# Broadcasting the selected tables' ids to all partitions by DMA, as int16 through DRAM, for the later selection steps, with three stage buffers instead of four

A Trainium2 kernel in raw Bass, reviewed for correctness before it was run.

## The reference

~~~python
import numpy as np
import jax
import jax.numpy as jnp
def _softmax(x, axis=-1):
    return jax.nn.softmax(x, axis=axis)
def _gelu(x):
    return jax.nn.gelu(x, approximate=True)
def _silu(x):
    return jax.nn.silu(x)
def _sigmoid(x):
    return jax.nn.sigmoid(x)
def _layernorm(x, axis=-1, eps=1e-05):
    m = jnp.mean(x, axis=axis, keepdims=True)
    v = jnp.var(x, axis=axis, keepdims=True)
    return (x - m) / jnp.sqrt(v + eps)
def _scatter_add(tgt, idx, src, axis=0):
    return tgt.at[idx].add(src)
def _segment_sum(src, seg, n):
    return jax.ops.segment_sum(src, seg, n)
kernel_name = 'mk_dlrm_tower_d1_rec_r8_6b3d88'
def setup_inputs(seed: int=0):
    np.random.seed(seed)
    _w = jnp.asarray
    def _rec_inputs():
        import jax
        import jax.numpy as jnp
        _tk = jax.random.key(seed)
        ids = jnp.stack([jax.random.randint(jax.random.fold_in(_tk, 200 + f), (512,), 0, v, jnp.int32) for f, v in enumerate([125000, 1000, 12500, 1250, 1250, 1000, 1000, 1000, 1250, 1250, 1250, 1000, 1000, 12500, 1000, 1000, 1250, 1250, 12500, 12500, 12500, 12500, 1000, 1000, 1000, 1000])], axis=1)
        tbl_0 = 0.05 * jax.random.normal(jax.random.fold_in(_tk, 500 + 0), (125000, 128), jnp.float32)
        tbl_1 = 0.05 * jax.random.normal(jax.random.fold_in(_tk, 500 + 1), (1000, 128), jnp.float32)
        tbl_2 = 0.05 * jax.random.normal(jax.random.fold_in(_tk, 500 + 2), (12500, 128), jnp.float32)
        tbl_3 = 0.05 * jax.random.normal(jax.random.fold_in(_tk, 500 + 3), (1250, 128), jnp.float32)
        tbl_4 = 0.05 * jax.random.normal(jax.random.fold_in(_tk, 500 + 4), (1250, 128), jnp.float32)
        tbl_5 = 0.05 * jax.random.normal(jax.random.fold_in(_tk, 500 + 5), (1000, 128), jnp.float32)
        tbl_6 = 0.05 * jax.random.normal(jax.random.fold_in(_tk, 500 + 6), (1000, 128), jnp.float32)
        tbl_7 = 0.05 * jax.random.normal(jax.random.fold_in(_tk, 500 + 7), (1000, 128), jnp.float32)
        tbl_8 = 0.05 * jax.random.normal(jax.random.fold_in(_tk, 500 + 8), (1250, 128), jnp.float32)
        tbl_9 = 0.05 * jax.random.normal(jax.random.fold_in(_tk, 500 + 9), (1250, 128), jnp.float32)
        tbl_10 = 0.05 * jax.random.normal(jax.random.fold_in(_tk, 500 + 10), (1250, 128), jnp.float32)
        tbl_11 = 0.05 * jax.random.normal(jax.random.fold_in(_tk, 500 + 11), (1000, 128), jnp.float32)
        tbl_12 = 0.05 * jax.random.normal(jax.random.fold_in(_tk, 500 + 12), (1000, 128), jnp.float32)
        tbl_13 = 0.05 * jax.random.normal(jax.random.fold_in(_tk, 500 + 13), (12500, 128), jnp.float32)
        tbl_14 = 0.05 * jax.random.normal(jax.random.fold_in(_tk, 500 + 14), (1000, 128), jnp.float32)
        tbl_15 = 0.05 * jax.random.normal(jax.random.fold_in(_tk, 500 + 15), (1000, 128), jnp.float32)
        tbl_16 = 0.05 * jax.random.normal(jax.random.fold_in(_tk, 500 + 16), (1250, 128), jnp.float32)
        tbl_17 = 0.05 * jax.random.normal(jax.random.fold_in(_tk, 500 + 17), (1250, 128), jnp.float32)
        tbl_18 = 0.05 * jax.random.normal(jax.random.fold_in(_tk, 500 + 18), (12500, 128), jnp.float32)
        tbl_19 = 0.05 * jax.random.normal(jax.random.fold_in(_tk, 500 + 19), (12500, 128), jnp.float32)
        tbl_20 = 0.05 * jax.random.normal(jax.random.fold_in(_tk, 500 + 20), (12500, 128), jnp.float32)
        tbl_21 = 0.05 * jax.random.normal(jax.random.fold_in(_tk, 500 + 21), (12500, 128), jnp.float32)
        tbl_22 = 0.05 * jax.random.normal(jax.random.fold_in(_tk, 500 + 22), (1000, 128), jnp.float32)
        tbl_23 = 0.05 * jax.random.normal(jax.random.fold_in(_tk, 500 + 23), (1000, 128), jnp.float32)
        tbl_24 = 0.05 * jax.random.normal(jax.random.fold_in(_tk, 500 + 24), (1000, 128), jnp.float32)
        tbl_25 = 0.05 * jax.random.normal(jax.random.fold_in(_tk, 500 + 25), (1000, 128), jnp.float32)
        _rk = jax.random.fold_in(_tk, 7)
        r_dense_features = 7.22013e-05 + 1.00017 * jax.random.normal(jax.random.fold_in(_rk, 101), (512, 128), jnp.float32)
        W_top1 = 0.0456912 * jax.random.normal(jax.random.fold_in(_tk, 801), (479, 512), jnp.float32)
        W_top2 = 0.0441942 * jax.random.normal(jax.random.fold_in(_tk, 802), (512, 256), jnp.float32)
        W_top3 = 0.0625 * jax.random.normal(jax.random.fold_in(_tk, 803), (256, 1), jnp.float32)
        b_top1 = jnp.zeros((512,), jnp.float32)
        b_top2 = jnp.zeros((256,), jnp.float32)
        return (r_dense_features, ids, tbl_0, tbl_1, tbl_2, tbl_3, tbl_4, tbl_5, tbl_6, tbl_7, tbl_8, tbl_9, tbl_10, tbl_11, tbl_12, tbl_13, tbl_14, tbl_15, tbl_16, tbl_17, tbl_18, tbl_19, tbl_20, tbl_21, tbl_22, tbl_23, tbl_24, tbl_25, W_top1, b_top1, W_top2, b_top2, W_top3)
    r_dense_features, ids, tbl_0, tbl_1, tbl_2, tbl_3, tbl_4, tbl_5, tbl_6, tbl_7, tbl_8, tbl_9, tbl_10, tbl_11, tbl_12, tbl_13, tbl_14, tbl_15, tbl_16, tbl_17, tbl_18, tbl_19, tbl_20, tbl_21, tbl_22, tbl_23, tbl_24, tbl_25, W_top1, b_top1, W_top2, b_top2, W_top3 = _rec_inputs()
    def _L0_rec_setup():
        import jax, jax.numpy as jnp
        import numpy as np
        FEATURE_NUM = 27
        key = jax.random.key(seed)
        k1, k2 = jax.random.split(key)
        B, N, D = (8192, FEATURE_NUM - 1, 128)
        dense_features = jax.random.normal(k1, (B, D), dtype=jnp.float32)
        sparse_features = jax.random.normal(k2, (B, N, D), dtype=jnp.float32)
        return {'dense_features': dense_features, 'sparse_features': sparse_features}
    _L0_rec_all = _L0_rec_setup()
    _L0_rec_in = {k: v for k, v in _L0_rec_all.items() if k in ()}
    del _L0_rec_all
    return {'r_dense_features': r_dense_features, 'ids': ids, 'tbl_0': tbl_0, 'tbl_1': tbl_1, 'tbl_2': tbl_2, 'tbl_3': tbl_3, 'tbl_4': tbl_4, 'tbl_5': tbl_5, 'tbl_6': tbl_6, 'tbl_7': tbl_7, 'tbl_8': tbl_8, 'tbl_9': tbl_9, 'tbl_10': tbl_10, 'tbl_11': tbl_11, 'tbl_12': tbl_12, 'tbl_13': tbl_13, 'tbl_14': tbl_14, 'tbl_15': tbl_15, 'tbl_16': tbl_16, 'tbl_17': tbl_17, 'tbl_18': tbl_18, 'tbl_19': tbl_19, 'tbl_20': tbl_20, 'tbl_21': tbl_21, 'tbl_22': tbl_22, 'tbl_23': tbl_23, 'tbl_24': tbl_24, 'tbl_25': tbl_25, 'W_top1': W_top1, 'b_top1': b_top1, 'W_top2': W_top2, 'b_top2': b_top2, 'W_top3': W_top3}
def reference(r_dense_features, ids, tbl_0, tbl_1, tbl_2, tbl_3, tbl_4, tbl_5, tbl_6, tbl_7, tbl_8, tbl_9, tbl_10, tbl_11, tbl_12, tbl_13, tbl_14, tbl_15, tbl_16, tbl_17, tbl_18, tbl_19, tbl_20, tbl_21, tbl_22, tbl_23, tbl_24, tbl_25, W_top1, b_top1, W_top2, b_top2, W_top3):
    import jax
    import jax.numpy as jnp
    def _L0_rec_ref(dense_features, sparse_features):
        import jax, jax.numpy as jnp
        import numpy as np
        FEATURE_NUM = 27
        combined = jnp.concatenate([dense_features[:, None, :], sparse_features], axis=1)
        interactions = jnp.einsum('bfd,bgd->bfg', combined, combined)
        iu, ju = jnp.triu_indices(FEATURE_NUM, k=1)
        return interactions[:, iu, ju]
    e = jnp.stack([tbl_0[ids[:, 0]], tbl_1[ids[:, 1]], tbl_2[ids[:, 2]], tbl_3[ids[:, 3]], tbl_4[ids[:, 4]], tbl_5[ids[:, 5]], tbl_6[ids[:, 6]], tbl_7[ids[:, 7]], tbl_8[ids[:, 8]], tbl_9[ids[:, 9]], tbl_10[ids[:, 10]], tbl_11[ids[:, 11]], tbl_12[ids[:, 12]], tbl_13[ids[:, 13]], tbl_14[ids[:, 14]], tbl_15[ids[:, 15]], tbl_16[ids[:, 16]], tbl_17[ids[:, 17]], tbl_18[ids[:, 18]], tbl_19[ids[:, 19]], tbl_20[ids[:, 20]], tbl_21[ids[:, 21]], tbl_22[ids[:, 22]], tbl_23[ids[:, 23]], tbl_24[ids[:, 24]], tbl_25[ids[:, 25]]], axis=1)
    z = _L0_rec_ref(r_dense_features, e)
    z = z.reshape(z.shape[0], -1)
    h = jnp.concatenate([z, r_dense_features], axis=1)
    h = jnp.maximum(h @ W_top1 + b_top1, 0.0)
    h = jnp.maximum(h @ W_top2 + b_top2, 0.0)
    y = h @ W_top3
    return y
_drawn_inputs = setup_inputs
def setup_inputs(seed=0):
    import zlib
    import numpy as np
    out = dict(_drawn_inputs(seed))
    spreads = {'b_top1': (0.0, 0.1), 'b_top2': (0.0, 0.1)}
    factors = {}
    for name, (base, spread) in spreads.items():
        noise = np.random.default_rng([zlib.crc32(name.encode()), seed]).standard_normal(out[name].shape)
        drawn = base * np.exp(spread * noise) if base else spread * noise
        out[name] = jnp.asarray(drawn.astype(out[name].dtype))
    for name, factor in factors.items():
        out[name] = (out[name] * factor).astype(out[name].dtype)
    return out
~~~

## The kernel before

This version passed the check below.

Parts that the change does not touch are left out, as marked.

~~~python
import concourse.bass as bass
from concourse import mybir
from contextlib import ExitStack
N_TABLES = 26
CHUNKS = 8
SELECTED = 12
def dlrm_tower_kernel(nc, ids, ids_rows, dense, sel_tables, tables, second, w1, w2, b2, w3, out):
    f32, f32r, i32 = mybir.dt.float32, mybir.dt.float32r, mybir.dt.int32
    ACT, ALU = mybir.ActivationFunctionType, mybir.AluOpType
    P = 128
    T = ids.shape[1]
    S = len(sel_tables)
    F = S + 1 + len(tables)
    M = len(tables)
    RP = sel_tables[0].shape[0] // CHUNKS
    R = F // 2
    Q = 4
    SLOT = 32
    SB = P // Q
    U = 4
    HB = SB // U
    NS = R + 1
    NK = -(-NS // Q)
    NG = -(-M // Q)
    H1, H2 = w1.shape[2], w2.shape[2]
    C1 = H1 // P
    HH, CH = H1 // 2, C1 // 2
    BP = T * P
    TB = 4
    HT = 4
    RB = 2
    GB = 3
    WS = 2
    WARM = 12
    WV = -(-(NK + 1) // WS)
    LEAD = RP - RP % 16
    table_parts = [slice(0, LEAD), slice(LEAD, RP)]
    steps = [(0,)] + [(1,)] * (1 - S % 2) + [(i, i + 1) for i in range(2 - S % 2, S, 2)]
    NSTEP = len(steps)
    last_single = 1 - S % 2
    def step_of(i):
        return [n for n in range(NSTEP) if i in steps[n]][0]
    def group(q):
        return range(Q * q, min(Q * q + Q, M))
    def moved(t):
        return (t, "moved", None)
    groups = [(t, q) for t in (0, 1) for q in range(NG)]
    AFTER = [max(0, min(n - 1, NG)) for n in range(NSTEP + 1)]
    turns = groups + [moved(0)]
# ... lines 50 to 52 left out
    def turns_after(n):
        return turns[AFTER[n]:AFTER[n + 1]]
    bank_of = [4 + n % 2 if n < AFTER[-1] else 3 + (n - AFTER[-1] + 1) % 3 for n in range(len(turns))]
    def user_before(n):
        return max([m for m in range(n) if bank_of[m] == bank_of[n]], default=None)
    def by_act(n):
        return n < AFTER[-1] or (turns[n][-1] is not None and turns[n][1] % 2 == 0)
    def act_turns(n):
        return len([m for m in range(n) if by_act(m)])
    def dve_turns(n):
        return n - act_turns(n)
    def loads(i):
        return sum(len(table_parts) if n < S else 1 for n in range(i % TB, i + 1, TB))
    def piece(i):
        return slice(WS * (i - S), min(WS * (i - S + 1), NK + 1))
    def by_dve(n, c):
        return (CHUNKS - 1) * n + c + 1
    def used(n, c):
        return CHUNKS * n + c + 1
    with ExitStack() as ctx:
        def sb(name, shape, dt=f32):
            return ctx.enter_context(nc.sbuf_tensor(name, shape, dt))
        def sem(name):
            return ctx.enter_context(nc.semaphore(name))
        ids_sb = sb("ids_sb", [P, T, M], i32)
        ids_i = sb("ids_i", [S, BP], i32)
        ids_f = sb("ids_f", [S, BP], f32r)
        ident = sb("ident", [P, P])
        ident_r = sb("ident_r", [S, S], f32r)
        rows = sb("rows", [P, RB, M, P])
        feats = sb("feats", [P, T, SB, Q, SLOT])
        ids_bc = [sb(f"ids_bc{i}", [P, 2, BP]) for i in range(2)]
        tab_hi = [sb(f"tab_hi{i}", [P, CHUNKS, P], f32r) for i in range(HT)]
        tab_lo = [sb(f"tab_lo{i}", [P, CHUNKS, P], f32r) for i in range(HT)]
        onehots = sb("onehots", [P, CHUNKS, 2, BP], f32r)
        stage = [sb(f"stage{i}", [P, CHUNKS * P]) for i in range(TB)]
        distance = sb("distance", [P, 2, BP])
        row_of_i = sb("row_of_i", [RP, CHUNKS], i32)
        row_of = sb("row_of", [RP, CHUNKS])
        dense_sb = sb("dense_sb", [P, T, P])
        dense_hi = sb("dense_hi", [P, T, P], f32r)
        dense_lo = sb("dense_lo", [P, T, P], f32r)
        picked = [sb(f"picked{i}", [P, NK, Q, SB]) for i in range(2)]
        sampled = [ids_bc[i][:, 0, :].rearrange("p (k n) -> p k n", k=NK) for i in range(2)]
        pairs_hi = [sb(f"pairs_hi{i}", [P, NK, P], f32r) for i in range(2)]
        pairs_lo = [sb(f"pairs_lo{i}", [P, NK, P], f32r) for i in range(2)]
        spare = onehots[:].rearrange("p c e n -> p (c e n)")[:, 0:2 * (NK + 1) * H1]
        w1_hi, w1_lo = (spare.rearrange("p (v k n) -> p v k n", v=2, n=H1)[:, v] for v in (0, 1))
        w2_hi = sb("w2_hi", [P, C1, H2], f32r)
        w2_lo = sb("w2_lo", [P, C1, H2], f32r)
        w3_bc = sb("w3_bc", [P, H2])
        b2_sb = sb("b2_sb", [2, H2])
        b2_hi = sb("b2_hi", [2, H2], f32r)
# ... lines 106 to 115 left out
        second_of = sb("second_of", [P, NK, Q], i32)
        banks = ctx.enter_context(nc.psum_tensor("banks", [P, 8, H1], f32))
        l1_ps, l2_ps = banks[:, 6, :], banks[:, 7, :]
        l2_last = banks[:, 2, :]
        def bank(n, k):
            return banks[:, 2 * (n % 2) + k, :]
        def spread_bank(n):
            return 7 if n == 1 and len(steps[n]) == 1 else 6
        def tr_ps(n):
            return banks[:, bank_of[n], :].rearrange("p (c n) -> p c n", n=P)
        def gram_ps(u):
            return banks[:, u % GB, 0:HB * SLOT].rearrange("p (i g) -> p i g", g=SLOT)
        def l1_half(e):
            return l1_ps[:, 0:HH] if e == 0 else banks[:, 1, 0:HH]
        def tab_part(i, part):
            return (tab_lo if part else tab_hi)[i % HT][0:RP, :, :]
        def onehot(n, c):
            at = slice(0, 2) if len(steps[n]) == 2 else slice(n, n + 1)
            return onehots[0:RP, c, at, :]
        def ids_of(n):
            return ids_bc[n % 2][:, 0:len(steps[n]), :]
        ids_loaded = sem("ids_loaded")
        ids_rows_loaded = sem("ids_rows_loaded")
        ids_float = sem("ids_float")
        ident_r_ready = sem("ident_r_ready")
        ids_spread = sem("ids_spread")
        ids_copied = sem("ids_copied")
        small_loaded = sem("small_loaded")
        dense_loaded = sem("dense_loaded")
        second_loaded = sem("second_loaded")
        stage_loaded = [sem(f"stage_loaded{i}") for i in range(TB)]
        gathered = [[sem(f"gathered{t}_{q}") for q in range(NG)] for t in range(T)]
        half_loaded = sem("half_loaded")
        half_hi_ready = sem("half_hi_ready")
        row_numbers = sem("row_numbers")
        hi_ready = sem("hi_ready")
        lo_ready = sem("lo_ready")
        onehot_by_dve = sem("onehot_by_dve")
        distance_ready = sem("distance_ready")
        onehot_by_act = sem("onehot_by_act")
        onehot_used = sem("onehot_used")
        selected_copied = sem("selected_copied")
        zeroed = sem("zeroed")
        ident_ready = sem("ident_ready")
        pads_ready = sem("pads_ready")
        transposed = sem("transposed")
        turn_by_act = sem("turn_by_act")
        turn_by_dve = sem("turn_by_dve")
# ... lines 164 to 185 left out
        def turn_views(t, q):
            w = len(group(q))
            src = tr_ps(turns.index((t, q)))[:, 0:w, :].rearrange("p f n -> p n f")
            dst = feats[:, t, :, :, S + 1 + Q * q:S + 1 + Q * q + w].rearrange("p i s f -> p (i s) f")
# ... lines 190 to 198 left out
        def _(sp):
            sp.dma_start(ids_sb[:], ids).then_inc(ids_loaded, 16)
            sp.dma_start(ids_i[:], ids_rows).then_inc(ids_rows_loaded, 16)
            for i in range(S + WV + 1):
                if i >= TB:
                    sp.wait_ge(lo_ready, i - TB + 1)
                if i < S:
                    src = sel_tables[i].rearrange("(p c) d -> p (c d)", c=CHUNKS)
                    if i == 0:
                        half_row = CHUNKS * P // 2
                        for part in table_parts:
                            sp.dma_start(stage[0][part, 0:half_row], src[part, 0:half_row]).then_inc(half_loaded, 16)
                        for part in table_parts:
                            sp.dma_start(stage[0][part, half_row:], src[part, half_row:]).then_inc(stage_loaded[0], 16)
                    else:
                        for part in table_parts:
                            sp.dma_start(stage[i % TB][part, :], src[part, :]).then_inc(stage_loaded[i % TB], 16)
                else:
                    src = w1[:, piece(i), :] if i < S + WV else w2
                    src = src.rearrange("p c n -> p (c n)")
                    sp.dma_start(stage[i % TB][:, 0:src.shape[1]], src).then_inc(stage_loaded[i % TB], 16)
                if i == 2:
                    sp.dma_start(dense_sb[:].rearrange("d t p -> d (t p)"), dense).then_inc(dense_loaded, 16)
                    sp.dma_start(second_sb[:], second).then_inc(second_loaded, 16)
            sp.dma_start(b2_sb[:], b2[0, :].partition_broadcast(2)).then_inc(small_loaded, 16)
            sp.dma_start(w3_bc[:], w3[0, :].partition_broadcast(P)).then_inc(small_loaded, 16)
            sp.wait_ge(y_rows_ready, 1)
            sp.dma_start(out.rearrange("p t -> t p"), y_rows).then_inc(stored, 16)
            sp.wait_ge(stored, 16)
        @block.gpsimd
        def _(pool):
            nc.gpsimd.memset(ident[:], 0.0).then_inc(zeroed, 1)
            pool.wait_ge(zeroed, 1)
            nc.gpsimd.affine_select(out=ident[:], in_=ident[:], compare_op=ALU.not_equal, fill=1.0, base=0,
                                    pattern=[[-1, P]], channel_multiplier=1).then_inc(ident_ready, 1)
            nc.gpsimd.iota(row_of_i[:], pattern=[[1, CHUNKS]], base=0, channel_multiplier=CHUNKS).then_inc(
                row_numbers, 1)
            pool.wait_ge(ids_loaded, 16)
            for t in range(T):
                for m in range(M):
                    if t >= RB and m % Q == 0:
                        pool.wait_ge(transposed, turns.index((t - RB, m // Q)) + 1)
                    nc.gpsimd.indirect_dma_start(
                        out=rows[:, t % RB, m, :], out_offset=None, in_=tables[m],
                        in_offset=bass.IndirectOffsetOnAxis(ap=ids_sb[:, t, m:m + 1], axis=0),
                    ).then_inc(gathered[t][m // Q], 16)
        @block.tensor
        def _(pe):
# ... lines 247 to 249 left out
            def spread_ids(n):
# ... lines 251 to 253 left out
                elif n > last_single:
                    pe.wait_ge(ids_copied, n)
                for k, i in enumerate(steps[n]):
                    last = nc.tensor.matmul(banks[:, spread_bank(n) + k, :], ident_r[:, i:i + 1].to_broadcast([S, P]), ids_f[:],
                                            start=True, stop=True)
                last.then_inc(ids_spread, 1)
            def select_one(n):
                i, = steps[n]
                if i == 0:
                    pe.wait_ge(half_hi_ready, 1)
                else:
                    pe.wait_ge(hi_ready, i + 1)
                for part in (0, 1):
                    if part == 1:
                        pe.wait_ge(lo_ready, i + 1)
                    for c in range(CHUNKS):
                        if part == 0 and i == 0 and c == CHUNKS // 2:
                            pe.wait_ge(hi_ready, 1)
                        if part == 0 and c < CHUNKS - 1:
                            pe.wait_ge(onehot_by_dve, by_dve(n, c))
                        if part == 0 and c == CHUNKS - 1:
                            pe.wait_ge(onehot_by_act, n + 1)
                        last = nc.tensor.matmul(bank(n, 0), tab_part(i, part)[:, c, :], onehots[0:RP, c, n, :],
                                                start=(part == 0 and c == 0), stop=(part == 1 and c == CHUNKS - 1))
                        if part == 1:
                            last.then_inc(onehot_used, 1)
            def select_pair(n):
                pe.wait_ge(hi_ready, steps[n][1] + 1)
                pe.wait_ge(lo_ready, steps[n][1] + 1)
                if n >= 2:
                    pe.wait_ge(selected_copied, n - 1)
                for c in range(CHUNKS):
                    if c < CHUNKS - 1:
                        pe.wait_ge(onehot_by_dve, by_dve(n, c))
                    else:
                        pe.wait_ge(onehot_by_act, n + 1)
                    for k, i in enumerate(steps[n]):
                        for part in (0, 1):
                            last = nc.tensor.matmul(bank(n, k), tab_part(i, part)[:, c, :], onehots[0:RP, c, k, :],
# ... lines 293 to 295 left out
            def free_turn(n):
                before = user_before(n)
                if before is None:
                    if bank_of[n] == 3:
                        pe.wait_ge(selected_copied, NSTEP)
                elif by_act(before):
                    pe.wait_ge(turn_by_act, act_turns(before + 1))
                else:
                    pe.wait_ge(turn_by_dve, dve_turns(before + 1))
            def transpose_group(t, q):
                n = turns.index((t, q))
                pe.wait_ge(gathered[t][q], 16 * len(group(q)))
                free_turn(n)
                for c, m in enumerate(group(q)):
                    last = nc.tensor.transpose(tr_ps(n)[:, c, :], rows[:, t % RB, m, :], ident[:])
                last.then_inc(transposed, 1)
            def gram(t, h):
                u = U * t + h
                if u == 0:
                    pe.wait_ge(selected_copied, NSTEP)
                    pe.wait_ge(dense_copied, 1)
                if h == 0:
# ... lines 318 to 321 left out
                if u >= GB:
                    pe.wait_ge(picked_by_dve, u - GB + 1)
                for i in range(HB):
                    for s in range(Q):
                        x = feats[:, t, HB * h + i, s, 0:F]
                        last = nc.tensor.matmul(gram_ps(u)[SLOT * s:SLOT * s + F, i, 0:F], x, x, start=True, stop=True)
                last.then_inc(gram_done, 1)
            def move_picked(t):
                n = turns.index(moved(t))
                pe.wait_ge(sampled_ready, t + 1)
                free_turn(n)
                for k in range(NK):
                    last = nc.tensor.transpose(tr_ps(n)[:, k, :], sampled[t % 2][:, k, :], ident[:])
                last.then_inc(transposed, 1)
            def dense_products(t, acc, cols):
                nc.tensor.matmul(acc, dense_hi[:, t, :], w1_hi[:, 0, cols], start=True, stop=False)
                nc.tensor.matmul(acc, dense_hi[:, t, :], w1_lo[:, 0, cols], start=False, stop=False)
                nc.tensor.matmul(acc, dense_lo[:, t, :], w1_hi[:, 0, cols], start=False, stop=False)
            def layer1_dense(t):
                if t == 0:
                    pe.wait_ge(ids_copied, NSTEP)
                    pe.wait_ge(dense_lo_ready, 1)
                    pe.wait_ge(lo_ready, S + 1)
                else:
                    pe.wait_ge(h1_ready, t)
                dense_products(t, l1_ps, slice(0, H1))
            def layer1_hi(t, ks):
                pe.wait_ge(pairs_hi_ready, t + 1)
                for k in ks:
                    if t == 0:
                        pe.wait_ge(lo_ready, S + k // WS + 1)
                    x = pairs_hi[t % 2][:, k - 1, :]
                    nc.tensor.matmul(l1_ps, x, w1_hi[:, k, :], start=False, stop=False)
                    nc.tensor.matmul(l1_ps, x, w1_lo[:, k, :], start=False, stop=False)
            def layer1_lo(t):
                pe.wait_ge(turn_by_dve, dve_turns(turns.index(moved(t)) + 1))
                for k in range(1, NK + 1):
                    last = nc.tensor.matmul(l1_ps, pairs_lo[t % 2][:, k - 1, :], w1_hi[:, k, :], start=False,
                                            stop=(k == NK))
                last.then_inc(layer1_done, 1)
            def transpose_hidden(t):
# ... lines 363 to 368 left out
            def layer2_start(t, acc):
# ... lines 370 to 373 left out
                elif t < T - 1:
                    pe.wait_ge(y_ready, t)
                else:
                    pe.wait_ge(picked_by_dve, U * t + 3)
                nc.tensor.matmul(acc, ones[:], b2_rows[:], start=True, stop=False)
            def layer2_hi(t, acc, pieces=range(C1)):
                pe.wait_ge(h1T_hi_ready, t + (1 if pieces[0] == 0 else 2))
                for c in pieces:
                    nc.tensor.matmul(acc, h1T_hi[t % 2][:, c, :], w2_hi[:, c, :], start=False, stop=False)
                    nc.tensor.matmul(acc, h1T_hi[t % 2][:, c, :], w2_lo[:, c, :], start=False, stop=False)
            def layer2_lo(t, acc, pieces=range(C1)):
                n = turns.index((t, None) if t < T - 1 else (t, 0 if pieces[0] == 0 else 1, None))
                pe.wait_ge(turn_by_dve, dve_turns(n + 1))
                for c in pieces:
# ... lines 388 to 411 left out
                    last = nc.tensor.matmul(l1_half(e), pairs_lo[(T - 1) % 2][:, k - 1, :], w1_hi[:, k, cols],
                                            start=False, stop=(k == NK))
                last.then_inc(layer1_done, 1)
            def last_transpose_hidden(e):
                n = turns.index((T - 1, e, None))
                pe.wait_ge(h1_ready, T + e)
                free_turn(n)
                for c in range(CH):
                    at = HH * e + P * c
                    last = nc.tensor.transpose(tr_ps(n)[:, c, :], h1[(T - 1) % 2][:, at:at + P], ident[:])
                last.then_inc(transposed, 1)
            pe.wait_ge(ident_ready, 1)
            warm_up(WARM)
            spread_ids(0)
            spread_ids(1)
            for n in range(NSTEP):
                if len(steps[n]) == 1:
                    select_one(n)
                else:
                    select_pair(n)
                if n + 2 < NSTEP:
                    spread_ids(n + 2)
                for t, q in turns_after(n):
                    transpose_group(t, q)
            transpose_group(1, 0)
            transpose_group(1, 1)
            gram(0, 0)
            transpose_group(1, 2)
            gram(0, 1)
            transpose_group(1, 3)
            gram(0, 2)
            layer1_dense(0)
            gram(0, 3)
            move_picked(0)
            for t in range(1, T):
                gram(t, 0)
                layer1_hi(t - 1, range(1, 3))
                gram(t, 1)
                layer1_hi(t - 1, range(3, NK + 1))
                gram(t, 2)
                layer1_lo(t - 1)
# ... lines 453 to 482 left out
        def _(act):
            def copy_ids(n):
                act.wait_ge(ids_spread, n + 1)
                if n >= 2:
                    act.wait_ge(onehot_by_dve, by_dve(n - 2, CHUNKS - 2))
                    act.wait_ge(onehot_by_act, n - 1)
                first = spread_bank(n)
                nc.scalar.activation(ids_of(n), banks[:, first:first + len(steps[n]), :], ACT.Copy).then_inc(ids_copied, 1)
            def make_hi(i):
                act.wait_ge(stage_loaded[i % TB], 16 * loads(i))
                if i == S + WV:
                    nc.scalar.activation(w2_hi[:].rearrange("p c n -> p (c n)"), stage[i % TB][:],
                                         ACT.Copy).then_inc(hi_ready, 1)
                    return
                if i >= S:
                    act.wait_ge(onehot_used, used(NSTEP - 1, CHUNKS - 1))
                    dst = w1_hi[:, piece(i), :].rearrange("p k n -> p (k n)")
                    nc.scalar.activation(dst, stage[i % TB][:, 0:dst.shape[1]], ACT.Copy).then_inc(hi_ready, 1)
                    return
                if i >= HT:
                    act.wait_ge(onehot_used, used(step_of(i - HT), CHUNKS - 1))
                src = stage[i % TB][0:RP, :].rearrange("p (c d) -> p c d", d=P)
                first = CHUNKS // 2 if i == 0 else 0
                nc.scalar.activation(tab_part(i, 0)[:, first:, :], src[:, first:, :], ACT.Copy).then_inc(hi_ready, 1)
            def make_first_half_hi():
                act.wait_ge(half_loaded, 16 * len(table_parts))
                src = stage[0][0:RP, :].rearrange("p (c d) -> p c d", d=P)
                nc.scalar.activation(tab_part(0, 0)[:, 0:CHUNKS // 2, :], src[:, 0:CHUNKS // 2, :],
                                     ACT.Copy).then_inc(half_hi_ready, 1)
            def make_distance(n):
                if n == 0:
                    act.wait_ge(row_numbers, 2)
                else:
                    act.wait_ge(onehot_by_act, n)
                act.wait_ge(ids_copied, n + 1)
                nc.scalar.activation(distance[0:RP, 0:len(steps[n]), :], ids_of(n)[0:RP], ACT.Abs, scale=-1.0,
                                     bias=row_of[:, CHUNKS - 1:CHUNKS]).then_inc(distance_ready, 1)
            def make_last_onehot(n):
                act.wait_ge(distance_ready, n + 1)
                if n > last_single:
                    act.wait_ge(onehot_used, used(n - 1, CHUNKS - 1))
                nc.scalar.activation(onehot(n, CHUNKS - 1), distance[0:RP, 0:len(steps[n]), :], ACT.Relu, scale=-1.0,
                                     bias=1.0).then_inc(onehot_by_act, 1)
            def copy_selected(n):
                act.wait_ge(onehot_used, used(n, CHUNKS - 1))
                w, first = len(steps[n]), steps[n][0]
                src = banks[:, 2 * (n % 2):2 * (n % 2) + w, :].rearrange("p f n -> p n f")
                dst = feats[:, :, :, :, first:first + w].rearrange("p t i s f -> p (t i s) f")
                nc.scalar.activation(dst, src, ACT.Copy).then_inc(selected_copied, 1)
            def hidden_hi(t, e=None):
                n = turns.index((t, None) if e is None else (t, e, None))
                pieces = slice(0, C1) if e is None else slice(CH * e, CH * (e + 1))
                act.wait_ge(transposed, n + 1)
                if t >= 2:
                    act.wait_ge(layer2_done, t - 1)
                dst = h1T_hi[t % 2][:, pieces, :]
                nc.scalar.activation(dst, tr_ps(n)[:, 0:dst.shape[1], :], ACT.Copy).then_inc(h1T_hi_ready, 1)
            def copy_turn(t, q):
                n = turns.index((t, q))
                if not by_act(n):
                    return
                act.wait_ge(transposed, n + 1)
                src, dst = turn_views(t, q)
                nc.scalar.activation(dst, src, ACT.Copy).then_inc(turn_by_act, 1)
            def copy_picked(t, h):
                act.wait_ge(gram_done, U * t + h + 1)
                if t >= 2:
                    act.wait_ge(sampled_ready, t - 1)
                src, dst = picked_views(t, h, 0)
                nc.scalar.activation(dst, src, ACT.Copy).then_inc(picked_by_act, 1)
            def split_hi(t):
                act.wait_ge(transposed, turns.index(moved(t)) + 1)
                if t >= 2:
                    act.wait_ge(layer1_done, t - 1)
                nc.scalar.activation(pairs_hi[t % 2][:], moved_view(t), ACT.Copy).then_inc(pairs_hi_ready, 1)
            def copy_dense():
                act.wait_ge(dense_loaded, 16)
                nc.scalar.activation(feats[:, :, :, :, S].rearrange("p t i s -> p (t i s)"),
                                     dense_sb[:].rearrange("p t n -> p (t n)"), ACT.Copy).then_inc(dense_copied, 1)
# ... lines 562 to 564 left out
            def prepare_bias():
                act.wait_ge(small_loaded, 32)
                nc.scalar.activation(b2_hi[:], b2_sb[:], ACT.Copy).then_inc(bias_hi_ready, 1)
                nc.scalar.activation(ones[:], ident[0:2, :], ACT.Relu, scale=0.0, bias=1.0).then_inc(ones_ready, 1)
            def relu1(t):
                act.wait_ge(layer1_done, t + 1)
                if t >= 2:
                    act.wait_ge(transposed, turns.index((t - 2, None)) + 1)
                nc.scalar.activation(h1[t % 2], l1_ps, ACT.Relu).then_inc(h1_ready, 1)
            def last_relu1(e):
                act.wait_ge(layer1_done, T + e)
                if e == 0:
                    act.wait_ge(transposed, turns.index((T - 3, None)) + 1)
                nc.scalar.activation(h1[(T - 1) % 2][:, HH * e:HH * (e + 1)], l1_half(e), ACT.Relu).then_inc(
                    h1_ready, 1)
            copy_ids(0)
            make_first_half_hi()
            copy_ids(1)
            make_hi(0)
            make_distance(0)
            make_last_onehot(0)
            for i in steps[1]:
                make_hi(i)
            make_distance(1)
            if last_single == 1:
                make_last_onehot(1)
            for n in range(1, NSTEP):
                if n + 1 < NSTEP:
                    for i in steps[n + 1]:
                        make_hi(i)
                    copy_ids(n + 1)
                if n > last_single:
                    make_last_onehot(n)
                copy_selected(n - 1)
                if n == 3:
                    copy_dense()
                for t, q in turns_after(n - 1):
                    copy_turn(t, q)
                if n + 1 < NSTEP:
                    make_distance(n + 1)
            copy_selected(NSTEP - 1)
            for t, q in turns_after(NSTEP - 1):
                copy_turn(t, q)
            copy_turn(1, 0)
            make_hi(S)
            copy_picked(0, 0)
            copy_turn(1, 2)
            copy_picked(0, 1)
            make_hi(S + 1)
            copy_picked(0, 2)
            copy_picked(0, 3)
# ... lines 616 to 638 left out
            hidden_hi(T - 1, 1)
        @block.vector
        def _(dve):
            def make_lo(i):
                dve.wait_ge(hi_ready, i + 1)
                if i == S + WV:
                    nc.vector.tensor_tensor(w2_lo[:].rearrange("p c n -> p (c n)"), stage[i % TB][:],
                                            w2_hi[:].rearrange("p c n -> p (c n)").bitcast(f32),
                                            ALU.subtract).then_inc(lo_ready, 1)
                    return
                if i >= S:
                    hi = w1_hi[:, piece(i), :].rearrange("p k n -> p (k n)")
                    lo = w1_lo[:, piece(i), :].rearrange("p k n -> p (k n)")
                    nc.vector.tensor_tensor(lo, stage[i % TB][:, 0:hi.shape[1]], hi.bitcast(f32),
                                            ALU.subtract).then_inc(lo_ready, 1)
                    return
                if i >= HT:
                    dve.wait_ge(onehot_used, used(step_of(i - HT), CHUNKS - 1))
                src = stage[i % TB][0:RP, :].rearrange("p (c d) -> p c d", d=P)
                nc.vector.tensor_tensor(tab_part(i, 1), src, tab_part(i, 0).bitcast(f32), ALU.subtract).then_inc(
                    lo_ready, 1)
            def make_onehots(n):
                dve.wait_ge(ids_copied, n + 1)
                for c in range(CHUNKS - 1):
                    if n > last_single:
                        dve.wait_ge(onehot_used, used(n - 1, c))
                    nc.vector.tensor_scalar(onehot(n, c), ids_of(n)[0:RP], row_of[:, c:c + 1], None,
                                            ALU.is_equal).then_inc(onehot_by_dve, 1)
            def copy_turn(t, q):
                n = turns.index((t, q))
                if by_act(n):
                    return
                dve.wait_ge(transposed, n + 1)
                src, dst = turn_views(t, q)
                nc.vector.tensor_copy(dst, src).then_inc(turn_by_dve, 1)
            def copy_picked(t, h):
                if t + h == 0:
                    dve.wait_ge(second_ready, 1)
                dve.wait_ge(picked_by_act, U * t + h + 1)
                src, dst = picked_views(t, h, 1)
                at = second_of[:].rearrange("p k j -> p (k j)")[:, 0:NS]
                nc.vector.copy_predicated(dst, at.unsqueeze(2).to_broadcast(list(src.shape)), src).then_inc(
                    picked_by_dve, 1)
            def order_by_sample(t):
                if t == 0:
                    dve.wait_ge(pads_ready, 1)
                    dve.wait_ge(onehot_used, used(NSTEP - 1, CHUNKS - 1))
                if t >= 2:
                    dve.wait_ge(transposed, turns.index(moved(t - 2)) + 1)
                dve.wait_ge(picked_by_dve, U * (t + 1))
                nc.vector.transpose(sampled[t % 2].rearrange("p k n -> p (k n)"),
                                    picked[t % 2][:].rearrange("p k j i -> p (k j i)")).then_inc(sampled_ready, 1)
            def split_lo(t):
                dve.wait_ge(pairs_hi_ready, t + 1)
                if t >= 2:
                    dve.wait_ge(layer1_done, t - 1)
                nc.vector.tensor_tensor(pairs_lo[t % 2][:], moved_view(t), pairs_hi[t % 2][:].bitcast(f32),
                                        ALU.subtract).then_inc(turn_by_dve, 1)
            def hidden_lo(t, e=None):
                n = turns.index((t, None) if e is None else (t, e, None))
                pieces = slice(0, C1) if e is None else slice(CH * e, CH * (e + 1))
                dve.wait_ge(h1T_hi_ready, t + 1 + (e or 0))
                if t >= 2:
                    dve.wait_ge(layer2_done, t - 1)
                dst, hi = h1T_lo[t % 2][:, pieces, :], h1T_hi[t % 2][:, pieces, :]
                nc.vector.tensor_tensor(dst, tr_ps(n)[:, 0:dst.shape[1], :], hi.bitcast(f32),
                                        ALU.subtract).then_inc(turn_by_dve, 1)
            def finish(t):
                if t == 0:
                    dve.wait_ge(small_loaded, 32)
                else:
                    dve.wait_ge(y_ready, t)
                dve.wait_ge(layer2_done, t + 1)
                acc = l2_ps if t < T - 1 else l2_last
                nc.vector.scalar_tensor_tensor(h2w3[:], acc[:, 0:H2], 0.0, w3_bc[:], ALU.max, ALU.mult,
                                               accum_out=y[:, t:t + 1]).then_inc(y_ready, 1)
            dve.wait_ge(row_numbers, 1)
            nc.vector.tensor_copy(row_of[:], row_of_i[:]).then_inc(row_numbers, 1)
            dve.wait_ge(ident_ready, 1)
            nc.vector.tensor_copy(ident_r[:], ident[0:S, 0:S]).then_inc(ident_r_ready, 1)
            nc.vector.tensor_scalar(minus_lower[:], ident[0:2, 1:2], -1.0, None, ALU.mult).then_inc(lower_ready, 1)
            dve.wait_ge(ids_rows_loaded, 16)
            nc.vector.tensor_copy(ids_f[:], ids_i[:]).then_inc(ids_float, 1)
            for i in range(2):
                last = nc.vector.memset(picked[i][:, NK - 1, 2:Q, :], 1.0)
            last.then_inc(pads_ready, 1)
            dve.wait_ge(row_numbers, 2)
            make_onehots(0)
            make_lo(0)
            if last_single == 1:
                make_onehots(1)
                make_lo(1)
            for n in range(last_single + 1, NSTEP):
                for i in steps[n]:
                    make_lo(i)
                make_onehots(n)
            dve.wait_ge(second_loaded, 16)
            nc.vector.tensor_copy(second_of[:], second_sb[:].rearrange("p j k -> p k j")).then_inc(second_ready, 1)
            dve.wait_ge(dense_hi_ready, 1)
            nc.vector.tensor_tensor(dense_lo[:].rearrange("d t (s i) -> d t s i", s=Q),
                                    dense_sb[:].rearrange("d t (i s) -> d t s i", s=Q),
                                    dense_hi[:].bitcast(f32).rearrange("d t (s i) -> d t s i", s=Q),
                                    ALU.subtract).then_inc(dense_lo_ready, 1)
            copy_turn(1, 1)
# ... lines 743 to 752 left out
            for v in range(3, WV + 1):
                make_lo(S + v)
            dve.wait_ge(bias_hi_ready, 1)
            dve.wait_ge(lower_ready, 1)
            nc.vector.scalar_tensor_tensor(b2_rows[:], b2_hi[:].bitcast(f32), minus_lower[:, 0:1], b2_sb[:], ALU.mult,
                                           ALU.add).then_inc(bias_ready, 1)
            for t in range(1, T):
# ... lines 760 to 778 left out
            finish(T - 1)
            dve.wait_ge(y_turned, 1)
            nc.vector.tensor_copy(y_rows.rearrange("t (i s) -> t s i", s=Q),
                                  l1_ps[0:T, 0:P].rearrange("t (s i) -> t s i", s=Q)).then_inc(y_rows_ready, 1)
def kernel(**inputs):
    import numpy as np
    import concourse.bacc as bacc
    from concourse import mybir
    from concourse.bass_utils import run_bass_kernel_spmd as run
    P, F, Q = 128, N_TABLES + 1, 4
    nc = bacc.Bacc("TRN2", target_bir_lowering=False, num_devices=1)
    arrays = {}
    def give(name, a):
        a = np.ascontiguousarray(a)
        arrays[f"in_{name}"] = a
        return nc.dram_tensor(f"in_{name}", a.shape, mybir.dt.from_np(a.dtype), kind="ExternalInput").ap()
    ids = np.asarray(inputs["ids"])
    B = ids.shape[0]
# ... lines 797 to 800 left out
    ids_rows = give("ids_rows", ids[:, chosen].T)
    ids = give("ids", ids[:, others].reshape(B // P, P, len(others)).transpose(1, 0, 2))
    dense = give("dense", np.asarray(inputs["r_dense_features"]).T)
    sel_tables = [give(f"tbl_{n}", np.asarray(inputs[f"tbl_{n}"])) for n in chosen]
    tables = [give(f"tbl_{n}", np.asarray(inputs[f"tbl_{n}"])) for n in others]
    W1 = np.asarray(inputs["W_top1"])
    R = F // 2
    NK = -(-(R + 1) // Q)
    w1 = np.zeros((P, NK + 1, W1.shape[1]), W1.dtype)
    second = np.zeros((Q, 32, Q, NK), np.int32)
    row = {pair: n for n, pair in enumerate((f, g) for f in range(F) for g in range(f + 1, F))}
    left = dict(row)
    for g in range(R + 1):
        for f in range(F):
            second[:, f, g % Q, g // Q] = (f - g) % F > R
            other = g + R if (f - g) % F > R else g
            pair = tuple(sorted((order[f], order[other])))
            if pair in left:
# ... lines 819 to 821 left out
    w1[64, NK] = np.asarray(inputs["b_top1"])
    w1[:, 0] = W1[len(row):]
    w1 = give("w1", w1)
    W2 = np.asarray(inputs["W_top2"])
# ... lines 826 to 828 left out
    out = nc.dram_tensor("out_0", (B, 1), mybir.dt.float32, kind="ExternalOutput").ap()
# ... lines 830 to 834 left out
~~~

## The change

The selection steps compare each row's id, spread over all partitions, with the row numbers to form one-hot matrices. Until now TensorE spread the ids with matmuls and ScalarE copied them out of PSUM. From step `BY_DMA` on, the ids are cast once to int16, stored to a DRAM scratch tensor, and read back with a partition broadcast on the Sync queue into two alternating buffers. This takes work off TensorE and ScalarE, and dropping one stage buffer pays for most of the new SBUF space.

~~~diff
--- before.py
+++ after.py
@@ -25,9 +25,10 @@
     H1, H2 = w1.shape[2], w2.shape[2]
     C1 = H1 // P
     HH, CH = H1 // 2, C1 // 2
     BP = T * P
-    TB = 4
+    TB = 3
+    BY_DMA = 3
     HT = 4
     RB = 2
     GB = 3
     WS = 2
@@ -75,14 +76,17 @@
         def sem(name):
             return ctx.enter_context(nc.semaphore(name))
         ids_sb = sb("ids_sb", [P, T, M], i32)
         ids_i = sb("ids_i", [S, BP], i32)
+        ids_h = sb("ids_h", [S, BP], mybir.dt.int16)
+        ids_short_rows = nc.dram_tensor("ids_short_rows", [S, BP], mybir.dt.int16).ap()
         ids_f = sb("ids_f", [S, BP], f32r)
         ident = sb("ident", [P, P])
         ident_r = sb("ident_r", [S, S], f32r)
         rows = sb("rows", [P, RB, M, P])
         feats = sb("feats", [P, T, SB, Q, SLOT])
         ids_bc = [sb(f"ids_bc{i}", [P, 2, BP]) for i in range(2)]
+        ids_bc_h = [sb(f"ids_bc_h{i}", [P, 2, BP], mybir.dt.int16) for i in range(2)]
         tab_hi = [sb(f"tab_hi{i}", [P, CHUNKS, P], f32r) for i in range(HT)]
         tab_lo = [sb(f"tab_lo{i}", [P, CHUNKS, P], f32r) for i in range(HT)]
         onehots = sb("onehots", [P, CHUNKS, 2, BP], f32r)
         stage = [sb(f"stage{i}", [P, CHUNKS * P]) for i in range(TB)]
@@ -132,15 +136,18 @@
         def onehot(n, c):
             at = slice(0, 2) if len(steps[n]) == 2 else slice(n, n + 1)
             return onehots[0:RP, c, at, :]
         def ids_of(n):
-            return ids_bc[n % 2][:, 0:len(steps[n]), :]
+            return (ids_bc if n < BY_DMA else ids_bc_h)[n % 2][:, 0:len(steps[n]), :]
         ids_loaded = sem("ids_loaded")
         ids_rows_loaded = sem("ids_rows_loaded")
         ids_float = sem("ids_float")
         ident_r_ready = sem("ident_r_ready")
         ids_spread = sem("ids_spread")
         ids_copied = sem("ids_copied")
+        ids_short = sem("ids_short")
+        ids_kept = sem("ids_kept")
+        ids_landed = [sem(f"ids_landed{i}") for i in range(2)]
         small_loaded = sem("small_loaded")
         dense_loaded = sem("dense_loaded")
         second_loaded = sem("second_loaded")
         stage_loaded = [sem(f"stage_loaded{i}") for i in range(TB)]
@@ -216,8 +223,20 @@
                 else:
                     src = w1[:, piece(i), :] if i < S + WV else w2
                     src = src.rearrange("p c n -> p (c n)")
                     sp.dma_start(stage[i % TB][:, 0:src.shape[1]], src).then_inc(stage_loaded[i % TB], 16)
+                n = BY_DMA + i - TB
+                if BY_DMA <= n < NSTEP:
+                    if n == BY_DMA:
+                        sp.wait_ge(ids_short, 1)
+                        sp.dma_start(ids_short_rows, ids_h[:]).then_inc(ids_kept, 16)
+                        sp.wait_ge(ids_kept, 16)
+                    if n >= BY_DMA + 2:
+                        sp.wait_ge(onehot_by_dve, by_dve(n - 2, CHUNKS - 2))
+                        sp.wait_ge(onehot_by_act, n - 1)
+                    for k, m in enumerate(steps[n]):
+                        sp.dma_start(ids_bc_h[n % 2][:, k, :], ids_short_rows[m, :].partition_broadcast(P)).then_inc(
+                            ids_landed[n % 2], 16)
                 if i == 2:
                     sp.dma_start(dense_sb[:].rearrange("d t p -> d (t p)"), dense).then_inc(dense_loaded, 16)
                     sp.dma_start(second_sb[:], second).then_inc(second_loaded, 16)
             sp.dma_start(b2_sb[:], b2[0, :].partition_broadcast(2)).then_inc(small_loaded, 16)
@@ -338,9 +357,9 @@
                 nc.tensor.matmul(acc, dense_hi[:, t, :], w1_lo[:, 0, cols], start=False, stop=False)
                 nc.tensor.matmul(acc, dense_lo[:, t, :], w1_hi[:, 0, cols], start=False, stop=False)
             def layer1_dense(t):
                 if t == 0:
-                    pe.wait_ge(ids_copied, NSTEP)
+                    pe.wait_ge(ids_copied, BY_DMA)
                     pe.wait_ge(dense_lo_ready, 1)
                     pe.wait_ge(lo_ready, S + 1)
                 else:
                     pe.wait_ge(h1_ready, t)
@@ -428,9 +447,9 @@
                 if len(steps[n]) == 1:
                     select_one(n)
                 else:
                     select_pair(n)
-                if n + 2 < NSTEP:
+                if n + 2 < BY_DMA:
                     spread_ids(n + 2)
                 for t, q in turns_after(n):
                     transpose_group(t, q)
             transpose_group(1, 0)
@@ -513,9 +532,12 @@
                 if n == 0:
                     act.wait_ge(row_numbers, 2)
                 else:
                     act.wait_ge(onehot_by_act, n)
-                act.wait_ge(ids_copied, n + 1)
+                if n < BY_DMA:
+                    act.wait_ge(ids_copied, n + 1)
+                else:
+                    act.wait_ge(ids_landed[n % 2], 16 * 2 * ((n - BY_DMA) // 2 + 1))
                 nc.scalar.activation(distance[0:RP, 0:len(steps[n]), :], ids_of(n)[0:RP], ACT.Abs, scale=-1.0,
                                      bias=row_of[:, CHUNKS - 1:CHUNKS]).then_inc(distance_ready, 1)
             def make_last_onehot(n):
                 act.wait_ge(distance_ready, n + 1)
@@ -591,9 +613,10 @@
             for n in range(1, NSTEP):
                 if n + 1 < NSTEP:
                     for i in steps[n + 1]:
                         make_hi(i)
-                    copy_ids(n + 1)
+                    if n + 1 < BY_DMA:
+                        copy_ids(n + 1)
                 if n > last_single:
                     make_last_onehot(n)
                 copy_selected(n - 1)
                 if n == 3:
@@ -657,9 +680,12 @@
                 src = stage[i % TB][0:RP, :].rearrange("p (c d) -> p c d", d=P)
                 nc.vector.tensor_tensor(tab_part(i, 1), src, tab_part(i, 0).bitcast(f32), ALU.subtract).then_inc(
                     lo_ready, 1)
             def make_onehots(n):
-                dve.wait_ge(ids_copied, n + 1)
+                if n < BY_DMA:
+                    dve.wait_ge(ids_copied, n + 1)
+                else:
+                    dve.wait_ge(ids_landed[n % 2], 16 * 2 * ((n - BY_DMA) // 2 + 1))
                 for c in range(CHUNKS - 1):
                     if n > last_single:
                         dve.wait_ge(onehot_used, used(n - 1, c))
                     nc.vector.tensor_scalar(onehot(n, c), ids_of(n)[0:RP], row_of[:, c:c + 1], None,
@@ -718,8 +744,9 @@
             nc.vector.tensor_copy(ident_r[:], ident[0:S, 0:S]).then_inc(ident_r_ready, 1)
             nc.vector.tensor_scalar(minus_lower[:], ident[0:2, 1:2], -1.0, None, ALU.mult).then_inc(lower_ready, 1)
             dve.wait_ge(ids_rows_loaded, 16)
             nc.vector.tensor_copy(ids_f[:], ids_i[:]).then_inc(ids_float, 1)
+            nc.vector.tensor_copy(ids_h[:], ids_i[:]).then_inc(ids_short, 1)
             for i in range(2):
                 last = nc.vector.memset(picked[i][:, NK - 1, 2:Q, :], 1.0)
             last.then_inc(pads_ready, 1)
             dve.wait_ge(row_numbers, 2)
~~~

## The check

The check is the build for the chip, then a run in the instruction-level simulator with its race detector on. The run must end, and the outputs must be finite and agree with the reference within bounds. The ways it can end:

A. it passes
B. a data race: two accesses to the same memory (SBUF, PSUM or DRAM) that nothing orders, a PSUM bank conflict among them
C. a semaphore race: a wait that different increments can meet, or an increment or clear that is not ordered with a wait and can change what the wait sees
D. deadlock or hang: instructions wait on each other for ever, whether the build finds the cycle, the simulator stops, or the run times out
E. NaN or inf turns up in an output or on the way
F. wrong values: finite, but they differ from the reference by more than the check allows
G. a read of memory that was never written or still holds another tile's data, or an access out of bounds
H. the build refuses the kernel: no space, an operand or instruction that the hardware rules do not allow, or a check of the builder such as low-precision accumulation
I. the chip stops the program with an error

## The review, before the run

Sizes: S = 12, RP = 125, CHUNKS = 8, NSTEP = 7. `steps` is (0), (1), (2,3), (4,5), (6,7), (8,9), (10,11). With `TB = 3` and `BY_DMA = 3`, `n = BY_DMA + i - TB` gives n = i.

**Least trusted: the new waits in the Sync loop.** They sit in the same in-order stream that loads the tables.

- At i = 5, Sync loads table 5. Then n = 5 satisfies `if n >= BY_DMA + 2`.
- It waits `onehot_by_dve >= by_dve(3, 6)` = 28 and `sp.wait_ge(onehot_by_act, n - 1)`, which is 4.
- `onehot_by_act` is raised only by `make_last_onehot`. Steps 0 and 1 give 2, loop trip n = 2 gives 3, and trip n = 3 gives 4.
- ScalarE's trip n = 3 first runs `for i in steps[n + 1]: make_hi(i)`, that is `make_hi(6)` and `make_hi(7)`. Only afterwards does it run `make_last_onehot(3)`.
- `make_hi(6)` waits `stage_loaded[0] >= 16 * loads(6)`. `loads(6)` counts i = 0, 3, 6 at two parts each, so the wait is for 96.
- Tables 0 and 3 have given 64. The last 32 come from Sync's i = 6, which is behind the i = 5 wait.

So Sync waits for `make_last_onehot(3)`. ScalarE reaches that only after `make_hi(6)`, which needs the table that Sync has not issued.

No other engine breaks the cycle. VectorE can finish `make_onehots(3)`, so the 28 is met, but then it stops in `make_lo(6)` on `hi_ready >= 7`. TensorE stops in `select_pair(3)` on `onehot_by_act >= 4`. No other queue loads the selected tables.

Everything before this point does proceed:
- Tables 3, 4 and 5 need `lo_ready` 1, 2 and 3, all reachable.
- The broadcasts for n = 3 and n = 4 have no buffer-reuse wait.
- `make_distance(3)` gets its 32 from `ids_landed[1]`.

**Other checks**
- `ids_landed`: each parity takes two DMAs per step, so 32 then 64. The waits `16 * 2 * ((n - BY_DMA) // 2 + 1)` give 32, 32, 64, 64 for n = 3..6. Safe.
- Reuse of `ids_bc_h`: the two waits cover the VectorE reads and, through `distance_ready`, ScalarE's read. The ordering is right; its position in the stream is not.
- DRAM scratch: the store waits on `ids_short`, and the reads follow `sp.wait_ge(ids_kept, 16)`. Safe.
- `stage` with three buffers: `lo_ready >= i - TB + 1` follows both readers, and `loads` uses TB. Safe.
- PSUM banks 6 and 7: the last spread is step 2. `layer1_dense(0)` waits `ids_copied >= BY_DMA`, which is its copy. Safe.
- TensorE and ScalarE trips agree: `n + 2 < BY_DMA` and `n + 1 < BY_DMA` each add only step 2.
- Numerics: ids lie below 1000, so int16 is exact, and fp32 compute inside VectorE and ScalarE compares them exactly.
- Dtypes: both DMA sides are int16, so there is no cast on a Sync queue. An int16 SBUF input to `tensor_scalar` and `activation` is an ordinary converted read.
- Space: one stage buffer frees 4 KiB per partition; `ids_bc_h` takes 4 KiB and `ids_h` 1 KiB, so the net is +1 KiB. The visible tensors sum to about 205 KiB. The Trainium skill's SBUF page gives about 208 KiB usable. With the hidden tensors it is tight, and this is the main rival outcome.

Chances: A 2%, B 2%, C 1%, D 87%, E 0.5%, F 1%, G 0.5%, H 5.5%, I 0.5%.

Forecast: D

## The result

The version deadlocked.

~~~text
DeadlockException: Deadlock detected!
simulate(): machine quiescent with 13 timeline(s) still parked — deadlock:
  core 0 I-1485: parked on SemWait { wait: SyncWait { sync_type: semaphore, id: 113, ant_name: Some("stage_loaded0"), wait_mode: sem_ge_imm, wait_value: Some(96), wait_reg: None }, receive_overhead_ns: 4 }
  core 0 I-1717: parked on SemWait { wait: SyncWait { sync_type: semaphore, id: 135, ant_name: Some("hi_ready"), wait_mode: sem_ge_imm, wait_value: Some(7), wait_reg: None }, receive_overhead_ns: 11 }
  core 0 I-240: parked on SemWait { wait: SyncWait { sync_type: semaphore, id: 145, ant_name: Some("transposed"), wait_mode: sem_ge_imm, wait_value: Some(3), wait_reg: None }, receive_overhead_ns: 8 }
  core 0 I-471: parked on DeviceAcquire { device: Engine { engine: PE, component: WAIT_STAGE }, role: OTHER, parts: DeviceParts { mask: 65535, mode: 0 } }
  core 0 I-471: parked on SemWait { wait: SyncWait { sync_type: semaphore, id: 139, ant_name: Some("onehot_by_act"), wait_mode: sem_ge_imm, wait_value: Some(4), wait_reg: None }, receive_overhead_ns: 29 }
  core 0 I-472: parked on DeviceAcquire { device: Engine { engine: PE, component: WAIT_STAGE }, role: OTHER, parts: DeviceParts { mask: 65535, mode: 0 } }
  core 0 I-473: parked on DeviceAcquire { device: Engine { engine: PE, component: WAIT_STAGE }, role: OTHER, parts: DeviceParts { mask: 65535, mode: 0 } }
  core 0 I-474: parked on DeviceAcquire { device: Engine { engine: PE, component: WAIT_STAGE }, role: OTHER, parts: DeviceParts { mask: 65535, mode: 0 } }
  core 0 I-476: parked on DeviceAcquire { device: Engine { engine: PE, component: WAIT_STAGE }, role: OTHER, parts: DeviceParts { mask: 65535, mode: 0 } }
  core 0 I-82: parked on SemWait { wait: SyncWait { sync_type: semaphore, id: 139, ant_name: Some("onehot_by_act"), wait_mode: sem_ge_imm, wait_value: Some(4), wait_reg: None }, receive_overhead_ns: 0 }
  Core 0: ACT waits for SP, SP waits for ACT.
  Core 0: ACT is stuck at I-1485 (EventSemaphore, just before kernel.py:525): stage_loaded0 (Sem113) is 64 and must be >= 96. SP I-85 (DMACopy, kernel.py:222) would add 16, but comes 2 instructions after I-82, where SP is stuck; 5 more instructions would add to it.
  Core 0: SP is stuck at I-82 (DMACopy, kernel.py:237): onehot_by_act (Sem139) is 3 and must be >= 4. ACT I-1492 (Activation, kernel.py:546) would add 1, but comes 5 instructions after I-1485, where ACT is stuck; 3 more instructions would add to it.
[cut]
~~~

## The repair

A later version passed the same check. Against the failing version:

~~~diff
--- before.py
+++ after.py
@@ -218,30 +218,21 @@
                         for part in table_parts:
                             sp.dma_start(stage[0][part, half_row:], src[part, half_row:]).then_inc(stage_loaded[0], 16)
                     else:
                         for part in table_parts:
                             sp.dma_start(stage[i % TB][part, :], src[part, :]).then_inc(stage_loaded[i % TB], 16)
                 else:
                     src = w1[:, piece(i), :] if i < S + WV else w2
                     src = src.rearrange("p c n -> p (c n)")
                     sp.dma_start(stage[i % TB][:, 0:src.shape[1]], src).then_inc(stage_loaded[i % TB], 16)
-                n = BY_DMA + i - TB
-                if BY_DMA <= n < NSTEP:
-                    if n == BY_DMA:
-                        sp.wait_ge(ids_short, 1)
-                        sp.dma_start(ids_short_rows, ids_h[:]).then_inc(ids_kept, 16)
-                        sp.wait_ge(ids_kept, 16)
-                    if n >= BY_DMA + 2:
-                        sp.wait_ge(onehot_by_dve, by_dve(n - 2, CHUNKS - 2))
-                        sp.wait_ge(onehot_by_act, n - 1)
-                    for k, m in enumerate(steps[n]):
-                        sp.dma_start(ids_bc_h[n % 2][:, k, :], ids_short_rows[m, :].partition_broadcast(P)).then_inc(
-                            ids_landed[n % 2], 16)
+                if i == 1:
+                    sp.wait_ge(ids_short, 1)
+                    sp.dma_start(ids_short_rows, ids_h[:]).then_inc(ids_kept, 16)
                 if i == 2:
                     sp.dma_start(dense_sb[:].rearrange("d t p -> d (t p)"), dense).then_inc(dense_loaded, 16)
                     sp.dma_start(second_sb[:], second).then_inc(second_loaded, 16)
             sp.dma_start(b2_sb[:], b2[0, :].partition_broadcast(2)).then_inc(small_loaded, 16)
             sp.dma_start(w3_bc[:], w3[0, :].partition_broadcast(P)).then_inc(small_loaded, 16)
             sp.wait_ge(y_rows_ready, 1)
             sp.dma_start(out.rearrange("p t -> t p"), y_rows).then_inc(stored, 16)
             sp.wait_ge(stored, 16)
         @block.gpsimd
@@ -501,18 +492,26 @@
         @block.scalar
         def _(act):
             def copy_ids(n):
                 act.wait_ge(ids_spread, n + 1)
                 if n >= 2:
                     act.wait_ge(onehot_by_dve, by_dve(n - 2, CHUNKS - 2))
                     act.wait_ge(onehot_by_act, n - 1)
                 first = spread_bank(n)
                 nc.scalar.activation(ids_of(n), banks[:, first:first + len(steps[n]), :], ACT.Copy).then_inc(ids_copied, 1)
+            def load_ids(n):
+                act.wait_ge(ids_kept, 16)
+                if n >= BY_DMA + 2:
+                    act.wait_ge(onehot_by_dve, by_dve(n - 2, CHUNKS - 2))
+                    act.wait_ge(onehot_by_act, n - 1)
+                for k, i in enumerate(steps[n]):
+                    act.dma_start(ids_bc_h[n % 2][:, k, :], ids_short_rows[i, :].partition_broadcast(P)).then_inc(
+                        ids_landed[n % 2], 16)
             def make_hi(i):
                 act.wait_ge(stage_loaded[i % TB], 16 * loads(i))
                 if i == S + WV:
                     nc.scalar.activation(w2_hi[:].rearrange("p c n -> p (c n)"), stage[i % TB][:],
                                          ACT.Copy).then_inc(hi_ready, 1)
                     return
                 if i >= S:
                     act.wait_ge(onehot_used, used(NSTEP - 1, CHUNKS - 1))
                     dst = w1_hi[:, piece(i), :].rearrange("p k n -> p (k n)")
@@ -606,18 +605,20 @@
             make_distance(0)
             make_last_onehot(0)
             for i in steps[1]:
                 make_hi(i)
             make_distance(1)
             if last_single == 1:
                 make_last_onehot(1)
             for n in range(1, NSTEP):
                 if n + 1 < NSTEP:
+                    if n + 1 >= BY_DMA:
+                        load_ids(n + 1)
                     for i in steps[n + 1]:
                         make_hi(i)
                     if n + 1 < BY_DMA:
                         copy_ids(n + 1)
                 if n > last_single:
                     make_last_onehot(n)
                 copy_selected(n - 1)
                 if n == 3:
                     copy_dense()
~~~

## Which parts matter

Each of these was run through the same check:

- only the part of the repair at lines 227 to 238 (from `n = BY_DMA + i - TB`) of the failing version: deadlocked, as before
- only the part of the repair at lines 510 to 510 (from `def make_hi(i):`) of the failing version: deadlocked, as before
- the repair without its part at lines 227 to 238 (from `n = BY_DMA + i - TB`) of the failing version: failed with a data race ("RaceCondition: Single-core race (core 0) / WRITE(ids_bc_h1) without proper synchronization with prior op WRITE(ids_bc_h1) that updates ids_landed1 to 16, but this WRITE only waited on ids_landed1 >= 0. Both are SDMA packets (numbered per (queue, engine) ring, over the whole run, in the order their producers registered them): prior is packets on HWDGE queue of SP (qSPDynamicHW) engines 0,1,2,3,4,5,6,7,8,9,10,11,12,13,14,15 (#15 on engine 0); current is packets on HWDGE queue of Activation (qActDynamicHW) engines 0,1,2,3,4,5,6,7,8,9,10,11,12,13,14,15 (#0 o")
- the repair without its part at lines 615 to 615 (from `for i in steps[n + 1]:`) of the failing version: deadlocked, as before

## Why

**The lines at fault.** The change put the new broadcasts into the Sync stream that also loads the tables. Before a broadcast may overwrite a buffer in use, the stream stops:

`sp.wait_ge(onehot_by_act, n - 1)`

With `TB = BY_DMA = 3`, `n = BY_DMA + i - TB` gives n = i. Sync therefore handles one step per table, although steps from 2 on consume two tables each.

**Code order on Sync.** Trip i = 5 loads table 5 and then waits `onehot_by_dve >= 28` and `onehot_by_act >= 4`. Table 6 is loaded in trip i = 6, after these waits.

**Code order on ScalarE.** Step 4 is (6, 7). Trip n = 3 of its loop first runs `for i in steps[n + 1]: make_hi(i)`, so `make_hi(6)` comes before `make_last_onehot(3)`. That last call is the fourth increment of `onehot_by_act`: two come before the loop and one in trip 2.

**The cycle.** `make_hi(6)` waits for `16 * loads(6)` = 96 on `stage_loaded[0]`. Tables 0 and 3 give 64, and the rest comes from table 6. Sync holds table 6 behind its wait for 4. ScalarE holds the fourth increment behind its wait for table 6.

The message gives these values: `stage_loaded0` is 64 against 96, and `onehot_by_act` is 3 against 4. The other waiters are downstream:
- VectorE is in `make_lo(6)` (`hi_ready` 7).
- TensorE is in `select_pair(3)` (`onehot_by_act` 4).
- The `transposed` 3 wait fits the gathers. That turn follows `select_pair(3)`.

**The repair.** It has three parts. The runs show that the first and the third are needed; no run leaves out the second alone, but by the code the call would then have no definition.
- Removing the Sync block (lines 227 to 238) takes the reuse waits out of the table stream. The store to DRAM stays on Sync, now at i = 1 and waiting only on `ids_short`.
- `load_ids` issues the broadcasts from ScalarE.
- The call at line 615 places `load_ids(n + 1)` at the start of trip n, ahead of `make_hi`.

For step 5 the call comes in trip 4. By then `make_last_onehot(3)` is already earlier in ScalarE's own stream. `make_onehots(3)` needs no table later than 5, and ScalarE converted tables 4 and 5 in trip 2. The new waits thus look back only, and Sync's loop waits only on `lo_ready` and `ids_short`. This removes the cycle; it does not hide it.

**The partial runs.** The first part alone, and the repair without the call, both deadlocked. In both, by the code, nothing raises `ids_landed`, so the step 3 waits cannot be met; their messages are not printed. The definition of `load_ids` alone is never called, so the old cycle stays. Without the first part, Sync and ScalarE both write `ids_bc_h1`, and the run failed with the data race.

**Not settled.** Moving the store from i = 3 to i = 1 was not tested apart from the rest. By the code it is not needed to break the cycle (not run). A repair that keeps the broadcasts on Sync with the table loads, and the `onehot_by_act` wait, the two buffers and ScalarE's order as they are, would have to place that wait of step n (n >= 5) after the loads of both tables of step n - 1 (not run). The int16 cast, the `ids_landed` counts and `TB = 3` stay unchanged in the version that passed.

## On a chip

The same hang would be expected on a chip, because both waits sit in the engines' own instruction streams and, by the code, every increment still to come of either semaphore lies behind the other wait. The Trainium skill's page on debugging hangs names an unsatisfiable set of semaphore waits as a cause, and an execute that outlives its timeout ends as `NRT_TIMEOUT` or status 1204. No chip run is shown.

## The review in hindsight

The review was right, and its numbers agree with the tool: `stage_loaded[0]` at 64 against 96, and `onehot_by_act` needing 4.

The deciding step was to follow ScalarE's trip n = 3 in code order and find `make_hi(6)` ahead of `make_last_onehot(3)`, then to see that table 6 is "behind the i = 5 wait". It also predicted where VectorE (`hi_ready >= 7`) and TensorE (`onehot_by_act >= 4`) would stop. Separating correct ordering of the buffer's reuse from a bad position in the stream was what kept the right wait from looking safe.

It gave the cycle but did not name the mismatch behind the bad position: the Sync loop advances one step per table while the steps from 2 on consume two. The space total, left as the main rival, did not decide anything, since the kernel was built and reached the simulator.

## What to carry to other kernels

When a buffer-reuse wait is added to an engine's in-order stream, list what that stream issues after the wait, and check whether the engine that meets the wait needs any of it first. Where a producer loop counts tables and a consumer loop counts steps, write out both with numbers for several trips, since the first reuse may come well after the first use. When issue moves to another queue, remove the old issue and add the new call together: here one without the other gave a deadlock or a data race.
